# A change to a kernel

A Trainium2 kernel in raw Bass. Each change is traced through the code before it is run; then its result is given, and at the end why.

## The inputs

From the reference program:

~~~python
kernel_name = 'mk_decoder_postln_d2_seqx_r4_c7c674'
~~~

The reference program's inputs, by name, type and shape:

~~~text
x: float32 [2, 1024, 256]
ctx_1024: float32 [2, 64, 256]
mask_1x1xSxS2_fk1: float32 [1, 1, 1024, 64]
L0_attn_Wq: float32 [256, 256]
L0_attn_bq: float32 [256]
L0_attn_Wk: float32 [256, 256]
L0_attn_bk: float32 [256]
L0_attn_Wv: float32 [256, 256]
L0_attn_bv: float32 [256]
L0_attn_Wo: float32 [256, 256]
L0_attn_bo: float32 [256]
L0_xattn_wq_w: float32 [256, 256]
L0_xattn_wk_w: float32 [256, 256]
L0_xattn_wv_w: float32 [256, 256]
L0_xattn_dense_w: float32 [256, 256]
L0_xattn_wq_b: float32 [256]
L0_xattn_wk_b: float32 [256]
L0_xattn_wv_b: float32 [256]
L0_xattn_dense_b: float32 [256]
L0_ffn_weight: float32 [256, 256]
L0_ffn_bias: float32 [256]
L0_ffn_delta_w: float32 [256, 8]
L0_ffn_delta_act: float32 [1]
L1_attn_Wq: float32 [256, 1024]
L1_attn_bq: float32 [1024]
L1_attn_Wk: float32 [256, 256]
L1_attn_bk: float32 [256]
L1_attn_Wv: float32 [256, 256]
L1_attn_bv: float32 [256]
L1_attn_Wo: float32 [1024, 256]
L1_attn_bo: float32 [256]
L1_xattn_Wk: float32 [256, 256]
L1_xattn_bk: float32 [256]
L1_xattn_Wv: float32 [256, 256]
L1_xattn_bv: float32 [256]
L1_xattn_Wo: float32 [256, 256]
L1_xattn_bo: float32 [256]
L1_ffn_ln_gamma: float32 [256]
L1_ffn_ln_beta: float32 [256]
L1_ffn_router_w: float32 [8, 256]
L1_ffn_gate_up_w: float32 [8, 1024, 256]
L1_ffn_down_w: float32 [8, 256, 512]
~~~

## The kernel

This version passes the check below. Parts that the changes do not touch are left out, as marked.

~~~python
from contextlib import ExitStack, contextmanager
import numpy as np
import concourse.bass as bass
from concourse import mybir
F32 = mybir.dt.float32
F32R = mybir.dt.float32r
BF16 = mybir.dt.bfloat16
I32 = mybir.dt.int32
U32 = mybir.dt.uint32
ALU = mybir.AluOpType
ACT = mybir.ActivationFunctionType
AX = mybir.AxisListType
P = 128
BATCH, SEQ, D = 2, 1024, 256
N = BATCH * SEQ
TILES = N // P
SEQ_TILES = SEQ // P
KD = D // P
BANK = 512
WIDE = 2 * BANK
CHUNK = 64
GROUPS = WIDE // CHUNK
CTX = 64
HEADS = 16
DEPTH = D // HEADS
HALF_HEADS = HEADS // KD
NQ, NKV, HD = 16, 4, 64
QBLK = 32
NBLK = D // QBLK
EXPERTS, FF = 8, 512
KF = FF // P
LN_EPS = 1e-5
UNROLL = 2
SLOT_TILES = 2 * N // P + EXPERTS - 1
def need(engine, sem, count):
    if isinstance(count, int) and count <= 0:
        return
    engine.wait_ge(sem, count)
def apart(engine, waits_done):
    engine.sem_inc(waits_done, 1)
class Chain:
    def __init__(self, engine, sem, turn, steps):
        self.engine, self.sem, self.base, self.steps, self.n = engine, sem, turn * steps, steps, 0
    def __call__(self, instruction):
        self.n += 1
        instruction.then_inc(self.sem, 1)
        self.engine.wait_ge(self.sem, self.base + self.n)
    def end(self):
        assert self.n == self.steps, self.n
# ... lines 50 to 52 left out
    def take(t, turn, here):
        tiles = [t - lag if here(lag) else None for lag in range(depth + 1)]
        step(*tiles, turn % UNROLL) if turns else step(*tiles)
# ... lines 56 to 62 left out
class Core:
    def __init__(self, nc, ctx, dram, out):
# ... lines 65 to 70 left out
        self.ps = ctx.enter_context(nc.psum_tensor("ps", [P, 8 * BANK], F32))
# ... lines 72 to 78 left out
    def sb(self, ctx, name, shape, dtype=F32):
        return ctx.enter_context(self.nc.sbuf_tensor(name, shape, dtype))
    def sem(self, name):
        semaphore = self.sem_ctx.enter_context(self.nc.semaphore(name))
        self.stage_sems.append(semaphore)
        return semaphore
    @contextmanager
    def stage(self):
        with ExitStack() as ctx:
            self.sem_ctx, self.stage_sems = ctx, []
            yield ctx
            self.clear(self.stage_sems)
        self.sem_ctx = self.ctx
    def clear(self, semaphores):
        with self.nc.Block() as block:
            @block.gpsimd
            def _(pool):
                for semaphore in semaphores:
                    pool.sem_clear(semaphore)
class Tail:
    VARIANCE_STEPS = 2
# ... lines 100 to 114 left out
    def begin(self, bias_row, xt_bank, last=False):
        self.bias_row, self.last = bias_row, last
        self.xt = xt_bank[:, D:2 * D].rearrange("p (k t) -> p k t", k=KD)
        self.base += TILES
    def pool_residual(self, pool, u):
        nc = self.core.nc
        nc.gpsimd.tensor_tensor(self.resid[:], self.core.x_nat[:, u, :], self.bias_row, ALU.add).then_inc(self.resid_ready, 1)
    def pool_rstd(self, pool, u):
        nc = self.core.nc
        pool.wait_ge(self.var_ready, self.base + u + 1)
        nc.gpsimd.tensor_tensor(self.rstd[:], self.var_eps[:], self.core.neg_half[:], ALU.pow).then_inc(self.rstd_ready, 1)
    def pool_store(self, pool, u):
        nc = self.core.nc
        pool.wait_ge(self.xn_ready, self.base + u + 1)
        apart(pool, self.core.pool_waited)
        nc.gpsimd.tensor_copy(self.core.x_nat[:, u, :], self.xn[:]).then_inc(self.xn_stored, 1)
# ... lines 131 to 143 left out
    def dve_normalise(self, dve, u):
        nc = self.core.nc
        dve.wait_ge(self.rstd_ready, self.base + u + 1)
        if not self.last:
            need(dve, self.xt_ready, self.base + u)
        need(dve, self.xn_stored, self.base + u)
        nc.vector.tensor_scalar(self.xn[:], self.z[:], self.mv[:, 0:1], self.rstd[:, 0:1],
                                ALU.subtract, ALU.mult).then_inc(self.xn_ready, 1)
    def pe_output_free(self, pe, u):
        need(pe, self.y_read, self.base + u)
    def pe_transpose(self, pe, u):
        nc = self.core.nc
        pe.wait_ge(self.xn_ready, self.base + u + 1)
        need(pe, self.xt_copied, self.base + u)
        for k in range(KD):
            last = nc.tensor.transpose(self.xt[:, k, :], self.xn[:, k * P:(k + 1) * P], self.core.ident[:])
        last.then_inc(self.xt_ready, 1)
    def act_store_transposed(self, act, u):
        nc = self.core.nc
        act.wait_ge(self.xt_ready, self.base + u + 1)
        nc.scalar.copy(self.core.x_tr[:, :, bass.ds(u * P, P)], self.xt).then_inc(self.xt_copied, 1)
def stage_constants(core):
    nc = core.nc
    with nc.Block() as block:
        @block.gpsimd
        def _(pool):
            nc.gpsimd.memset(core.neg_half[:], -0.5).then_inc(core.consts_ready, 1)
            nc.gpsimd.memset(core.ident[:], 0.0).then_inc(core.ident_step, 1)
            pool.wait_ge(core.ident_step, 1)
            nc.gpsimd.affine_select(out=core.ident[:], in_=core.ident[:], compare_op=ALU.not_equal, fill=1.0, base=0,
                                    pattern=[[-1, P]], channel_multiplier=1).then_inc(core.consts_ready, 1)
            pool.wait_ge(core.consts_ready, 2)
def stage_chunk_attention(core, mx, prefetch):
    nc, dram = core.nc, core.dram
    x_tr = core.x_tr
    with core.stage() as ctx:
# ... lines 180 to 198 left out
        LAGS = 5
# ... lines 200 to 208 left out
        LOADS = 6
        SCALE = float(D) ** -0.5
# ... lines 211 to 215 left out
        def bank_free(engine, g):
            need(engine, proj_copied, g - 3)
# ... lines 218 to 384 left out
    def __init__(self, core, ctx, layer):
        self.pre, self.dram = f"xa{layer}", core.dram
        self.wq, self.wk, self.wv, self.wo = (core.sb(ctx, f"{self.pre}_w{c}", [P, KD, D]) for c in "qkvo")
        self.bq, self.bk = (core.sb(ctx, f"{self.pre}_b{c}", [P, KD]) for c in "qk")
        self.bv_row, self.bo_row = (core.sb(ctx, f"{self.pre}_b{c}_row", [P, D]) for c in "vo")
        self.ctx_tr = core.sb(ctx, f"{self.pre}_ctx_tr", [P, KD, BATCH * CTX])
        self.mask = core.sb(ctx, f"{self.pre}_mask", [P, SEQ_TILES, CTX]) if layer == 1 else None
        self.loaded = core.sem(f"{self.pre}_loaded")
        self.loads = 9 + (layer == 1)
    def load(self, sp):
        pre, dram = self.pre, self.dram
        for dst, name in ((self.wk, "wk"), (self.wv, "wv"), (self.wq, "wq"), (self.wo, "wo")):
            sp.dma_start(dst[:], dram[f"{pre}_{name}"].rearrange("(k p) n -> p k n", p=P)).then_inc(self.loaded, 16)
        sp.dma_start(self.ctx_tr[:], dram["ctx_tr"].rearrange("(k p) c -> p k c", p=P)).then_inc(self.loaded, 16)
        for dst, name in ((self.bq, "bq"), (self.bk, "bk"), (self.bv_row, "bv_row"), (self.bo_row, "bo_row")):
            sp.dma_start(dst[:], dram[f"{pre}_{name}"]).then_inc(self.loaded, 16)
        if self.mask is not None:
            sp.dma_start(self.mask[:], dram["mask"].rearrange("(n p) c -> p n c", p=P)).then_inc(self.loaded, 16)
def stage_cross_attention(core, layer, weights):
# ... lines 404 to 406 left out
    PAIRS = HEADS // 2
    with core.stage() as ctx:
# ... lines 409 to 432 left out
        LAGS = 5
        def sem(name):
            return core.sem(f"{pre}_{name}")
# ... lines 436 to 444 left out
        SCORE_SCALE = 1.0 / float(np.float32(np.sqrt(np.float32(DEPTH))))
# ... lines 446 to 461 left out
                def step(t, u1, u2, u3, u4, u5):
                    if u4 is not None:
                        tail.pool_rstd(pool, u4)
                    if u3 is not None:
                        tail.pool_residual(pool, u3)
                    if u4 is not None:
                        tail.pool_store(pool, u4)
# ... lines 469 to 631 left out
class Quantizer:
    MAGIC = 1.5 * 2.0 ** 23 * 0.5
    def __init__(self, nc, link, x, scaled, bits, amax, power, inverse, scale, blocks, out):
        self.nc, self.link, self.x, self.scaled, self.bits, self.out = nc, link, x, scaled, bits, out
        self.amax, self.power, self.inverse, self.scale = amax, power, inverse, scale
        self.grouped = [P, blocks, QBLK]
    @staticmethod
    def by_block(ap):
        return ap.rearrange("p (b i) -> p b i", i=QBLK)
    def block_scales(self):
        v, link, amax, power = self.nc.vector, self.link, self.amax, self.power
        link(v.tensor_reduce(amax, self.by_block(self.x), AX.X, ALU.max, apply_absolute_value=True))
        link(v.tensor_scalar(amax, amax, 1e-30, None, ALU.max))
        link(v.tensor_scalar(power.bitcast(U32), amax.bitcast(U32), 0x7F800000, None, ALU.bitwise_and))
        link(v.tensor_scalar(power, power, 0.25, None, ALU.mult))
        link(v.tensor_tensor(self.inverse, power, self.scale, ALU.mult))
        link(v.reciprocal(self.inverse, self.inverse))
    def scale_values(self):
        v, link, scaled = self.nc.vector, self.link, self.scaled
        link(v.tensor_tensor(self.by_block(scaled), self.by_block(self.x), self.inverse.unsqueeze(2).to_broadcast(self.grouped), ALU.mult))
        link(v.tensor_scalar(scaled, scaled, 6.0, -6.0, ALU.min, ALU.max))
    def find_steps(self):
        v, link = self.nc.vector, self.link
        link(v.tensor_scalar(self.bits.bitcast(U32), self.scaled.bitcast(U32), 0x7F800000, None, ALU.bitwise_and))
        link(v.tensor_scalar(self.bits, self.bits, 1.0, None, ALU.max))
    def round_values(self):
        v, link = self.nc.vector, self.link
        link(v.scalar_tensor_tensor(self.scaled, self.bits, self.MAGIC, self.scaled, ALU.mult, ALU.add))
        link(v.scalar_tensor_tensor(self.scaled, self.bits, -self.MAGIC, self.scaled, ALU.mult, ALU.add))
        return v.tensor_tensor(self.by_block(self.out), self.by_block(self.scaled), self.power.unsqueeze(2).to_broadcast(self.grouped), ALU.mult)
class MxWeights:
    PARTS = 3
    STEPS = 14
    BLOCKS = KD * NBLK
# ... lines 666 to 674 left out
    def begin(self, ctx):
        core = self.core
        self.w, self.scaled, self.rounded, self.rest = (core.sb(ctx, f"mx_w{n}", [P, KD, D]) for n in ("", "_scaled", "_rounded", "_rest"))
        self.delta, self.two = (core.sb(ctx, f"mx_{n}", [P, self.BLOCKS + 1]) for n in ("delta", "two"))
        self.amax, self.power, self.inverse, self.factor = (core.sb(ctx, f"mx_w_{n}", [P, self.BLOCKS])
                                                            for n in ("amax", "power", "inverse", "factor"))
    def load(self, sp):
        dram = self.core.dram
        sp.dma_start(self.delta[:], dram["mx_delta"]).then_inc(self.loaded, 16)
        sp.dma_start(self.w[:], dram["mx_w"].rearrange("(o p) i -> p o i", p=P)).then_inc(self.loaded, 16)
        sp.dma_start(self.bias_row[:], dram["mx_bias_row"]).then_inc(self.loaded, 16)
    def pool_tweak(self, pool):
        nc = self.core.nc
        nc.gpsimd.memset(self.two[:], 2.0).then_inc(self.two_ready, 1)
        pool.wait_ge(self.two_ready, 1)
        pool.wait_ge(self.halved, 1)
        nc.gpsimd.tensor_tensor(self.tweak[:], self.two[:], self.delta[:], ALU.pow).then_inc(self.tweak_ready, 1)
    def act_tanh(self, act):
        act.wait_ge(self.loaded, 16 * self.loads)
        self.core.nc.scalar.activation(self.delta[:], self.delta[:], ACT.Tanh, scale=4.0).then_inc(self.tanh_ready, 1)
# ... lines 695 to 701 left out
        def flat(ap):
            return ap.rearrange("p o i -> p (o i)")
# ... lines 704 to 714 left out
    def pe_transpose(self, pe):
        nc = self.core.nc
        pe.wait_ge(self.core.consts_ready, 2)
        pe.wait_ge(self.step, self.STEPS + 1)
        for o in range(KD):
            for k in range(KD):
                last = nc.tensor.transpose(self.core.ps_q[:, k * D + o * P:k * D + (o + 1) * P], self.rounded[:, o, k * P:(k + 1) * P],
                                           self.core.ident[:])
        last.then_inc(self.tr_ready, 1)
    def dve_split(self, dve):
        nc = self.core.nc
        dve.wait_ge(self.tr_ready, 1)
        w_tr = self.core.ps_q[:, 0:KD * D].rearrange("p (k o) -> p k o", k=KD)
        link = Chain(dve, self.parts_ready, 0, self.PARTS)
        link(nc.vector.tensor_copy(self.parts[:, 0], w_tr))
        link(nc.vector.tensor_tensor(self.rest[:], w_tr, self.parts[:, 0], ALU.subtract))
        link(nc.vector.tensor_copy(self.parts[:, 1], self.rest[:]))
        nc.vector.tensor_tensor(self.parts[:, 2], self.rest[:], self.parts[:, 1], ALU.subtract).then_inc(self.parts_ready, 1)
        link.end()
def stage_mxfp4(core, weights):
    nc, dram = core.nc, core.dram
    BATCH_TILES = 4
    FREE = BATCH_TILES * D
    QSTEPS = 12
    PARTS = weights.PARTS
    with core.stage() as ctx:
        x_scaled = core.sb(ctx, "mx_x_scaled", [P, FREE])
        bits = core.sb(ctx, "mx_bits", [P, FREE])
        amax = core.sb(ctx, "mx_amax", [P, BATCH_TILES * NBLK])
        power = core.sb(ctx, "mx_power", [P, BATCH_TILES * NBLK])
        inverse = core.sb(ctx, "mx_inverse", [P, BATCH_TILES * NBLK])
        x_q = core.sb(ctx, "mx_x_q", [P, TILES, D], BF16)
        xq_tr = core.sb(ctx, "mx_xq_tr", [P, KD, P], BF16)
        ident_bf = core.sb(ctx, "mx_ident", [P, P], BF16)
        tail = core.tail
        tail.begin(weights.bias_row[:], core.ps_ct)
        LAGS = 3
        def sem(name):
            return core.sem(f"mx_{name}")
        ident_ready = sem("ident_ready")
        x_step, xq_ready = sem("x_step"), sem("xq_ready")
        xq_tr_ready, xq_tr_copied = sem("xq_tr_ready"), sem("xq_tr_copied")
        xq_psum = core.ps_c[:, 0:P].bitcast(BF16).rearrange("p (k t) -> p k t", k=KD)
        with nc.Block() as block:
            @block.gpsimd
            def _(pool):
                def step(t, u1, u2, u3):
                    if u2 is not None:
                        tail.pool_rstd(pool, u2)
                    if u1 is not None:
                        tail.pool_residual(pool, u1)
                    if u2 is not None:
                        tail.pool_store(pool, u2)
                lagged(pool, TILES, LAGS, step)
            @block.scalar
            def _(act):
                def step(t, u1, u2, u3):
                    if u3 is not None:
                        tail.act_store_transposed(act, u3)
                    if t is not None:
                        act.wait_ge(xq_tr_ready, t + 1)
                        need(act, tail.y_ready, tail.base + t)
                        nc.scalar.copy(xq_tr[:], xq_psum).then_inc(xq_tr_copied, 1)
                lagged(act, TILES, LAGS, step)
            @block.tensor
            def _(pe):
                pe.wait_ge(ident_ready, 1)
                pe.wait_ge(weights.parts_ready, PARTS + 1)
                def step(t, u1, u2, u3):
                    if u3 is not None:
                        tail.pe_transpose(pe, u3)
                    if u1 is not None:
                        pe.wait_ge(xq_tr_copied, u1 + 1)
                        tail.pe_output_free(pe, u1)
                        for k in range(KD):
                            for part in range(PARTS):
                                last = nc.tensor.matmul(tail.y, xq_tr[:, k, :], weights.parts[:, part, k, :],
                                                        start=(k == 0 and part == 0), stop=(k == KD - 1 and part == PARTS - 1))
                        last.then_inc(tail.y_ready, 1)
                    if t is not None:
                        pe.wait_ge(xq_ready, t // BATCH_TILES + 1)
                        need(pe, xq_tr_copied, t)
                        for k in range(KD):
                            last = nc.tensor.transpose(xq_psum[:, k, :], x_q[:, t, k * P:(k + 1) * P], ident_bf[:])
                        last.then_inc(xq_tr_ready, 1)
                lagged(pe, TILES, LAGS, step)
            @block.vector
            def _(dve):
                dve.wait_ge(core.consts_ready, 2)
                nc.vector.tensor_copy(ident_bf[:], core.ident[:]).then_inc(ident_ready, 1)
                dve.wait_ge(core.x_loaded, 16)
                dve.wait_ge(weights.tweak_ready, 1)
                blocks = BATCH_TILES * NBLK
                def quantizer_of(g):
                    tiles = slice(g * BATCH_TILES, (g + 1) * BATCH_TILES)
                    return Quantizer(nc, Chain(dve, x_step, g, QSTEPS), core.x_nat[:, tiles, :].rearrange("p n d -> p (n d)"), x_scaled[:],
                                     bits[:], amax[:], power[:], inverse[:], weights.tweak[:, KD * NBLK:].to_broadcast([P, blocks]), blocks,
                                     x_q[:, tiles, :].rearrange("p n d -> p (n d)"))
                for g in range(TILES // BATCH_TILES + 1):
                    quantizer = quantizer_of(g) if g < TILES // BATCH_TILES else None
                    parts = () if quantizer is None else (quantizer.block_scales, quantizer.scale_values, quantizer.find_steps)
                    for i in range(BATCH_TILES):
                        u = (g - 1) * BATCH_TILES + i
                        if g >= 1:
                            tail.dve_variance(dve, u)
                        if i < len(parts):
                            parts[i]()
                        elif quantizer is not None:
                            quantizer.round_values().then_inc(xq_ready, 1)
                            quantizer.link.end()
                        if g >= 1:
                            tail.dve_normalise(dve, u)
class CausalWeights:
    def __init__(self, core, ctx):
        self.dram = core.dram
        self.wq = core.sb(ctx, "ga_wq", [P, KD, NQ * HD])
        self.wk, self.wv = (core.sb(ctx, f"ga_w{c}", [P, KD, NKV * HD]) for c in "kv")
        self.wo = core.sb(ctx, "ga_wo", [P, NQ * HD // P, D])
        self.bq = core.sb(ctx, "ga_bq", [P, NQ * HD // P])
        self.bk, self.bv = (core.sb(ctx, f"ga_b{c}", [P, NKV * HD // P]) for c in "kv")
        self.bo_row = core.sb(ctx, "ga_bo_row", [P, D])
        self.cos, self.sin = (core.sb(ctx, f"ga_{c}", [P, SEQ]) for c in ("cos", "sin"))
        self.row_mask = core.sb(ctx, "ga_row_mask", [2 * NQ // NKV, NQ // NKV])
        self.one_rows = core.sb(ctx, "ga_one_rows", [P, NKV])
        self.loaded = core.sem("ga_loaded")
        self.loads = 12
    def load(self, sp):
        dram = self.dram
        for dst, name in ((self.wk, "wk"), (self.wv, "wv"), (self.wq, "wq"), (self.wo, "wo")):
            sp.dma_start(dst[:], dram[f"ga_{name}"].rearrange("(k p) n -> p k n", p=P)).then_inc(self.loaded, 16)
        for dst, name in ((self.bq, "bq"), (self.bk, "bk"), (self.bv, "bv"), (self.bo_row, "bo_row"), (self.cos, "cos"),
                          (self.sin, "sin"), (self.row_mask, "row_mask"), (self.one_rows, "one_rows")):
            sp.dma_start(dst[:], dram[f"ga_{name}"]).then_inc(self.loaded, 16)
def stage_causal_attention(core, weights):
    nc, dram = core.nc, core.dram
    x_tr = core.x_tr
    R = NQ // NKV
    PAIRS = NKV // 2
    QT = NQ * HD // P
    GROUP_COUNT = SEQ_TILES * NKV
    ROPE_HALF = HD // 2
    PIECE = BANK // P
    LEAD = 2
    STEPS = range(-LEAD, GROUP_COUNT + 4)
    Q_BUFFERS = 3
    SPLIT_LAG = 3
    EARLY_MAXIMA = 2
    ROWS = 2 * R
    MASKED = -1e30
    K_SCALE = HD ** -0.5
    def half(kv):
        own = slice((kv % 2) * HD, (kv % 2 + 1) * HD)
        other = slice((1 - kv % 2) * HD, (2 - kv % 2) * HD)
        return own, other
    def blocks(m):
        return m // NKV + 1
    def exists(m):
        return 0 <= m < GROUP_COUNT
    first_block = [sum(blocks(i) for i in range(m)) for m in range(GROUP_COUNT + 1)]
    parts = [-(-blocks(m) * P // BANK) for m in range(GROUP_COUNT)]
    def maxima(m):
        units = []
        for part in range(parts[m]):
            k0, k1 = part * BANK, min((part + 1) * BANK, blocks(m) * P)
            heads = min(R, 1 << (BANK // (k1 - k0)).bit_length() - 1)
            units += [(h, heads, part, k0, k1) for h in range(0, R, heads)]
        return units
    first_max = [sum(len(maxima(i)) for i in range(m)) for m in range(GROUP_COUNT + 1)]
    K_PIECES, V_PIECES = 2 * PAIRS, 2 * PAIRS
    def q_tile(m):
        j, turn = divmod(m, NKV)
        return j + 2 if turn == 0 and 0 <= j < SEQ_TILES - 2 else None
    def q_piece(m):
        if q_tile(m) is not None:
            return q_tile(m), 1
        return (q_tile(m + 1), 0) if q_tile(m + 1) is not None else None
    uses = [("k", i) for i in range(K_PIECES)] + [("q", j, i) for j in range(2) for i in range(2)] + [("v", i) for i in range(V_PIECES)]
    FIRST_USES = len(uses)
    for m in STEPS:
        if exists(m + 1):
            uses.append(("rows", m))
        if q_piece(m) is not None:
            uses.append(("q", *q_piece(m)))
    use = dict((key, i) for i, key in enumerate(uses))
    with core.stage() as ctx:
        wq, wk, wv, wo, bq, bk, bv = (weights.wq, weights.wk, weights.wv, weights.wo, weights.bq, weights.bk, weights.bv)
        cos, sin, row_mask, one_rows, loaded, LOADS = (weights.cos, weights.sin, weights.row_mask, weights.one_rows, weights.loaded,
                                                       weights.loads)
        bk_scaled = core.sb(ctx, "ga_bk_scaled", [P, PAIRS])
        raw = [core.sb(ctx, f"ga_raw{i}", [P, SEQ]) for i in range(2)]
        swapped = [core.sb(ctx, f"ga_swapped{i}", [P, SEQ]) for i in range(2)]
        turned = [core.sb(ctx, f"ga_turned{i}", [P, SEQ]) for i in range(2)]
        k_hi = core.sb(ctx, "ga_k_hi", [P, NKV, SEQ], F32R)
        k_lo_ones = core.sb(ctx, "ga_k_lo_ones", [P, NKV, SEQ], F32R)
        v_ones = core.sb(ctx, "ga_v_ones", [P, SEQ_TILES, NKV, 2 * HD])
        q = [core.sb(ctx, f"ga_q{i}", [P, NKV, R, P], F32R) for i in range(Q_BUFFERS)]
        q_rows = [core.sb(ctx, f"ga_q_rows{i}", [P, R, P], F32R) for i in range(2)]
        top = core.sb(ctx, "ga_top", [P, R, SEQ // BANK])
        neg_top = core.sb(ctx, "ga_neg_top", [P, R])
        top_parts = core.sb(ctx, "ga_top_parts", [P, R, 2])
        e = [core.sb(ctx, f"ga_e{i}", [P, R, P]) for i in range(3)]
        sums = core.sb(ctx, "ga_sums", [P, BANK])
        recip = core.sb(ctx, "ga_recip", [P, BANK // QBLK])
        recip_rows = core.sb(ctx, "ga_recip_rows", [P, BANK])
        att = [core.sb(ctx, f"ga_att{i}", [P, QT, P]) for i in range(2)]
        v_tr = [buffer[:].rearrange("p g t -> p (g t)") for buffer in att]
        ident_bf = core.sb(ctx, "ga_ident", [P, P], BF16)
        mask_q, mask_k = (core.sb(ctx, f"ga_mask_{c}", [P, P], BF16) for c in "qk")
        tail = core.tail
        tail.begin(weights.bo_row[:], core.ps_y)
        ps_top = [core.ps[:, i * BANK:(i + 1) * BANK] for i in (0, 1)]
        ps_score = [core.ps[:, i * BANK:(i + 1) * BANK] for i in (2, 3)]
        ps_att = [core.ps[:, i * BANK:(i + 1) * BANK] for i in (4, 6)]
        ps_piece = core.ps[:, 5 * BANK:6 * BANK]
        ps_first = [ps_piece, ps_att[1]]
        def bank_of(key):
            return ps_first[use[key] % 2 if use[key] < FIRST_USES else 0]
        ps_v = [core.ps[:, i * BANK:(i + 1) * BANK] for i in (2, 3, 4, 7)]
        def sem(name):
            return core.sem(f"ga_{name}")
        masks_step, masks_ready, bias_scaled = sem("masks_step"), sem("masks_ready"), sem("bias_scaled")
        def tail_tile(m):
            j, turn = divmod(m, NKV)
            return j - 1 if turn == 1 and 1 <= j <= SEQ_TILES else None
        per_sequence = dict((name, sem(name)) for name in (
            "bank_ready", "bank_read", "raw_ready", "swap_done0", "swap_done1", "rope_step", "cos_done", "sin_done", "turned_ready", "hi_ready",
            "lo_ready", "v_tr_ready", "v_copied", "max_ready", "max_done", "parts_ready", "q_rows_ready", "score_ready",
            "e_ready", "e_used", "att_done", "dve_step"))
        s = per_sequence
        JOBS = PAIRS + SEQ_TILES
        SWAP_DMAS = 16 * P // ROPE_HALF
        def swap_done(r):
            return s[f"swap_done{r % 2}"], SWAP_DMAS * (r // 2 + 1)
        with nc.Block() as block:
            @block.vector
            def _(dve):
                nc.vector.memset(v_ones[:], 1.0).then_inc(masks_ready, 1)
                dve.wait_ge(core.consts_ready, 2)
                nc.vector.tensor_copy(ident_bf[:], core.ident[:]).then_inc(masks_ready, 1)
                dve.wait_ge(loaded, 16 * LOADS)
                nc.vector.tensor_scalar_mul(bk_scaled[:], bk[:], K_SCALE).then_inc(bias_scaled, 1)
                nc.vector.tensor_copy(k_lo_ones[:], one_rows[:].unsqueeze(2).to_broadcast([P, NKV, SEQ])).then_inc(masks_ready, 1)
                for buffer in q_rows:
                    nc.vector.memset(buffer[:].bitcast(F32), 0.0).then_inc(masks_ready, 1)
            @block.gpsimd
            def _(pool):
                nc.gpsimd.memset(mask_q[:], 0.0).then_inc(masks_step, 1)
                nc.gpsimd.memset(mask_k[:], 0.0).then_inc(masks_step, 1)
                pool.wait_ge(masks_step, 2)
                nc.gpsimd.affine_select(out=mask_q[:], in_=mask_q[:], compare_op=ALU.is_ge, fill=MASKED, base=0,
                                        pattern=[[-1, P]], channel_multiplier=1).then_inc(masks_ready, 1)
                nc.gpsimd.affine_select(out=mask_k[:], in_=mask_k[:], compare_op=ALU.is_ge, fill=MASKED, base=0,
                                        pattern=[[1, P]], channel_multiplier=-1).then_inc(masks_ready, 1)
        with nc.Fori(0, BATCH) as b:
            with nc.Block() as block:
                @block.sync
                def _(sp):
                    for r in range(JOBS):
                        sp.wait_ge(s["raw_ready"], 2 * (r + 1))
                        need(sp, s["sin_done"], r - 1)
                        for i in range(P // ROPE_HALF):
                            sp.dma_start(swapped[r % 2][i * ROPE_HALF:(i + 1) * ROPE_HALF, :],
                                         raw[r % 2][(i ^ 1) * ROPE_HALF:((i ^ 1) + 1) * ROPE_HALF, :]).then_inc(swap_done(r)[0], 16)
                    for r in (JOBS - 2, JOBS - 1):
                        sp.wait_ge(*swap_done(r))
                @block.tensor
                def _(pe):
                    pe.wait_ge(loaded, 16 * LOADS)
                    pe.wait_ge(masks_ready, 7)
                    def take_bank(key):
                        need(pe, s["bank_read"], use[key])
                    def project(key, w, tiles, start, width):
                        bank = bank_of(key)
                        if use[key] < FIRST_USES:
                            need(pe, s["bank_read"], use[key] - 1)
                        else:
                            take_bank(key)
                        for i, g in enumerate(tiles):
                            for k in range(KD):
                                last = nc.tensor.matmul(bank[:, i * width:(i + 1) * width], w[:, k, g * P:(g + 1) * P],
                                                        x_tr[:, k, bass.ds(b * SEQ + start, width)], start=(k == 0), stop=(k == KD - 1))
                        last.then_inc(s["bank_ready"], 1)
                    def project_q(j, i):
                        project(("q", j, i), wq, range(i * PIECE, (i + 1) * PIECE), j * P, P)
                    def project_all(kind, w):
                        for c in range(PAIRS):
                            for n in range(2):
                                project((kind, 2 * c + n), w, [c], n * BANK, BANK)
                    project_all("k", wk)
                    for j in range(2):
                        for i in range(2):
# ... lines 1006 to 1019 left out
                        unit = first_max[m] + w
                        if w == 0 and kv == 0:
                            pe.wait_ge(s["hi_ready"], PAIRS + j + 1)
                            pe.wait_ge(s["lo_ready"], PAIRS + j + 1)
                        need(pe, s["max_done"], unit - 1)
                        ps = ps_top[unit % 2][:, 0:heads * (k1 - k0)].rearrange("p (h k) -> p h k", h=heads)
                        diagonal = k1 == blocks(m) * P
                        for i in range(heads):
                            queries = q[j % Q_BUFFERS][:, kv, h0 + i, :]
                            nc.tensor.matmul(ps[:, i, :], queries, k_hi[:, kv, k0:k1], start=True, stop=False)
                            last = nc.tensor.matmul(ps[:, i, :], queries[own], k_lo_ones[own, kv, k0:k1], start=False, stop=not diagonal)
                            if diagonal:
                                last = nc.tensor.matmul(ps[:, i, k1 - k0 - P:], ident_bf[:], mask_q[:], start=False, stop=True)
                        last.then_inc(s["max_ready"], 1)
                    def score_block(m, kb):
                        j, kv = divmod(m, NKV)
                        own, _ = half(kv)
                        unit = first_block[m] + kb
                        keys = slice(kb * P, (kb + 1) * P)
                        need(pe, s["e_ready"], unit - 1)
                        if unit == 0:
                            pe.wait_ge(s["v_copied"], 2 * PAIRS)
                        if kb == 0:
                            pe.wait_ge(s["q_rows_ready"], m + 1)
                            pe.wait_ge(s["bank_read"], use["rows", m - 1] + 1)
                        ps = ps_score[unit % 2].rearrange("p (h t) -> p h t", h=R)
                        nc.tensor.matmul(ps, k_hi[:, kv, keys], q[j % Q_BUFFERS][:, kv], start=True, stop=False)
                        diagonal = kb == j
                        last = nc.tensor.matmul(ps, k_lo_ones[:, kv, keys], q_rows[m % 2][:], start=False, stop=not diagonal)
                        if diagonal:
                            last = nc.tensor.matmul(ps, ident_bf[:], mask_k[:].unsqueeze(1).to_broadcast([P, R, P]),
                                                    start=False, stop=True)
                        last.then_inc(s["score_ready"], 1)
                    def weigh_values(m, kb):
                        kv = m % NKV
                        unit = first_block[m] + kb
                        if kb == 0:
                            need(pe, s["att_done"], m - 1)
                        pe.wait_ge(s["e_ready"], unit + 1)
                        nc.tensor.matmul(ps_att[m % 2].rearrange("p (h t) -> p h t", h=R), v_ones[:, kb, kv, :], e[unit % 3][:],
                                         start=(kb == 0), stop=(kb == blocks(m) - 1)).then_inc(s["e_used"], 1)
                    for m in STEPS:
                        u = tail_tile(m)
                        if u is not None:
                            pe.wait_ge(s["att_done"], NKV * (u + 1))
                            need(pe, tail.xt_copied, tail.base + b * SEQ_TILES + u)
                            for g in range(QT):
                                last = nc.tensor.matmul(tail.y, att[u % 2][:, g, :], wo[:, g, :], start=(g == 0), stop=(g == QT - 1))
                            last.then_inc(tail.y_ready, 1)
                        count = blocks(m) if exists(m) else 1
                        units = len(maxima(m + LEAD)) if exists(m + LEAD) else 0
                        for kb in range(count):
                            if exists(m):
                                score_block(m, kb)
                            if kb == 0 and exists(m + 1):
                                pe.wait_ge(s["parts_ready"], m + LEAD)
                                take_bank(("rows", m))
                                nc.tensor.transpose(ps_piece[0:ROWS, 0:P], top_parts[:].rearrange("p h i -> p (h i)"),
                                                    core.ident[:]).then_inc(s["bank_ready"], 1)
                            for w in range(units * kb // count, units * (kb + 1) // count):
                                max_scores(m + LEAD, w)
                            if exists(m) and kb >= 1:
                                weigh_values(m, kb - 1)
                        if q_piece(m) is not None:
                            project_q(*q_piece(m))
                        if exists(m):
                            weigh_values(m, count - 1)
                        if tail_tile(m - 2) is not None:
                            tail.pe_transpose(pe, b * SEQ_TILES + tail_tile(m - 2))
                @block.scalar
                def _(act):
                    act.wait_ge(loaded, 16 * LOADS)
                    act.wait_ge(bias_scaled, 1)
                    def copy_q(j, i):
                        r = PAIRS + j
                        act.wait_ge(s["bank_ready"], use["q", j, i] + 1)
                        need(act, s["cos_done"], r - 1)
                        act.wait_ge(*swap_done(r - 2))
                        for g in range(PIECE):
                            t = i * PIECE + g
                            last = nc.scalar.activation(raw[r % 2][:, t * P:(t + 1) * P], bank_of(("q", j, i))[:, g * P:(g + 1) * P], ACT.Identity,
                                                        bias=bq[:, t:t + 1])
                        last.then_inc(s["bank_read"], 1)
                        act.wait_ge(s["bank_read"], use["q", j, i] + 1)
                        act.sem_inc(s["raw_ready"], 1)
                    def split_high_k(c):
                        act.wait_ge(s["sin_done"], c + 1)
                        for kv in (2 * c, 2 * c + 1):
                            own, other = half(kv)
                            nc.scalar.copy(k_hi[own, kv, :], turned[c][own, :])
                            last = nc.scalar.copy(k_hi[other, kv, :], turned[c][own, :])
                        last.then_inc(s["hi_ready"], 1)
                    def split_high_q(j):
                        act.wait_ge(s["sin_done"], PAIRS + j + 1)
                        if j >= Q_BUFFERS:
                            act.wait_ge(s["score_ready"], first_block[NKV * (j - Q_BUFFERS + 1)])
                        for lane in range(2):
                            own, _ = half(lane)
                            last = nc.scalar.copy(q[j % Q_BUFFERS][own].rearrange("p (c i) r t -> p c i (r t)", i=2)[:, :, lane, :],
                                                  turned[j % 2][own, :].rearrange("p (c n) -> p c n", c=PAIRS))
                        last.then_inc(s["hi_ready"], 1)
                    def copy_piece(key, to, **scaled):
                        act.wait_ge(s["bank_ready"], use[key] + 1)
                        nc.scalar.activation(to, bank_of(key), ACT.Identity, **scaled).then_inc(s["bank_read"], 1)
                    for c in range(PAIRS):
                        for n in range(2):
                            copy_piece(("k", 2 * c + n), raw[c % 2][:, n * BANK:(n + 1) * BANK], bias=bk_scaled[:, c:c + 1], scale=K_SCALE)
                            act.wait_ge(s["bank_read"], use["k", 2 * c + n] + 1)
                            act.sem_inc(s["raw_ready"], 1)
                    copy_q(0, 0)
                    copy_q(0, 1)
                    split_high_k(0)
                    copy_q(1, 0)
                    copy_q(1, 1)
                    split_high_k(1)
                    for c in range(PAIRS):
                        for n in range(2):
                            copy_piece(("v", 2 * c + n), v_tr[c][:, n * BANK:(n + 1) * BANK], bias=bv[:, c:c + 1])
                        if c == 0:
                            split_high_q(0)
                    for i in range(2 * PAIRS):
                        c, t0 = i // 2, (i % 2) * PIECE
                        act.wait_ge(s["v_tr_ready"], i + 1)
                        ps = ps_v[i].rearrange("p (t f) -> p t f", t=PIECE)
                        nc.scalar.copy(v_ones[:, t0:t0 + PIECE, 2 * c, 0:HD], ps[:, :, 0:HD])
                        nc.scalar.copy(v_ones[:, t0:t0 + PIECE, 2 * c + 1, HD:2 * HD], ps[:, :, HD:2 * HD]).then_inc(s["v_copied"], 1)
                    split_high_q(1)
                    def place_q(m):
                        j, kv = divmod(m, NKV)
                        own, _ = half(kv)
                        need(act, s["score_ready"], first_block[m - 1] if m >= 2 else 0)
                        act.wait_ge(s["hi_ready"], PAIRS + j + 1)
                        nc.scalar.copy(q_rows[m % 2][own], q[j % Q_BUFFERS][own, kv].bitcast(F32)).then_inc(s["q_rows_ready"], 1)
                    for m in STEPS:
                        if exists(m):
                            for kb in range(blocks(m)):
                                unit = first_block[m] + kb
                                act.wait_ge(s["score_ready"], unit + 1)
                                need(act, s["e_used"], unit - 2)
                                nc.scalar.activation(e[unit % 3][:].rearrange("p h t -> p (h t)"), ps_score[unit % 2],
                                                     ACT.Exp).then_inc(s["e_ready"], 1)
                                if kb == 0 and exists(m + 1):
                                    place_q(m + 1)
                        elif m == -1:
                            place_q(0)
                        if q_piece(m) is not None:
                            copy_q(*q_piece(m))
                        if q_tile(m - SPLIT_LAG) is not None:
                            split_high_q(q_tile(m - SPLIT_LAG))
                        if tail_tile(m - 2) is not None:
                            tail.act_store_transposed(act, b * SEQ_TILES + tail_tile(m - 2))
                def turn_features(engine, ops, link, r):
                    tokens = slice(0, SEQ) if r < PAIRS else slice((r - PAIRS) * P, (r - PAIRS + 1) * P)
                    copies = SEQ // (tokens.stop - tokens.start)
                    shape = [P, copies, tokens.stop - tokens.start]
                    def table(ap):
                        return ap[:, tokens].unsqueeze(1).to_broadcast(shape)
                    def wide(ap):
                        return ap[:].rearrange("p (g t) -> p g t", g=copies)
                    engine.wait_ge(s["raw_ready"], 2 * (r + 1))
                    need(engine, s["hi_ready"], r - 1)
                    need(engine, s["lo_ready"], r - 1)
                    ops.tensor_tensor(wide(turned[r % 2]), wide(raw[r % 2]), table(cos), ALU.mult).then_inc(s["cos_done"], 1)
                    engine.wait_ge(*swap_done(r))
                    link(ops.tensor_tensor(wide(swapped[r % 2]), wide(swapped[r % 2]), table(sin), ALU.mult))
                    engine.wait_ge(s["cos_done"], r + 1)
                    ops.tensor_tensor(turned[r % 2][:], turned[r % 2][:], swapped[r % 2][:], ALU.add).then_inc(s["sin_done"], 1)
                def split_low_q(engine, ops, link, j):
                    engine.wait_ge(s["hi_ready"], PAIRS + j + 1)
                    engine.wait_ge(s["lo_ready"], PAIRS + j)
                    for lane in range(2):
                        own, other = half(lane)
                        def of_lane(rows):
                            return q[j % Q_BUFFERS][rows].rearrange("p (c i) r t -> p c i (r t)", i=2)[:, :, lane, :]
                        link(ops.tensor_tensor(of_lane(other), turned[j % 2][own, :].rearrange("p (c n) -> p c n", c=PAIRS),
                                               of_lane(own).bitcast(F32), ALU.subtract))
                    engine.sem_inc(s["lo_ready"], 1)
                @block.gpsimd
                def _(pool):
                    pool.wait_ge(loaded, 16 * LOADS)
                    link = Chain(pool, s["rope_step"], 0, 0)
                    turn_features(pool, nc.gpsimd, link, PAIRS + 1)
                    split_low_q(pool, nc.gpsimd, link, 1)
                    for m in STEPS:
                        if q_tile(m) is not None:
                            turn_features(pool, nc.gpsimd, link, PAIRS + q_tile(m))
                        if q_tile(m - SPLIT_LAG) is not None:
                            if m >= NKV:
                                pool.wait_ge(tail.xn_stored, tail.base + b * SEQ_TILES + m // NKV)
                            split_low_q(pool, nc.gpsimd, link, q_tile(m - SPLIT_LAG))
                        u = tail_tile(m)
                        if u is not None:
                            tail.pool_residual(pool, b * SEQ_TILES + u)
                            tail.pool_rstd(pool, b * SEQ_TILES + u)
                            tail.pool_store(pool, b * SEQ_TILES + u)
                @block.vector
                def _(dve):
                    dve.wait_ge(masks_ready, 7)
                    link = Chain(dve, s["dve_step"], 0, 0)
                    dve.wait_ge(loaded, 16 * LOADS)
                    def split_low_k(c):
                        dve.wait_ge(s["hi_ready"], c + 1)
                        for kv in (2 * c, 2 * c + 1):
                            own, _ = half(kv)
                            last = nc.vector.tensor_tensor(k_lo_ones[own, kv, :], turned[c][own, :], k_hi[own, kv, :].bitcast(F32), ALU.subtract)
                        last.then_inc(s["lo_ready"], 1)
                    def find_maximum(m, w):
                        h0, heads, part, k0, k1 = maxima(m)[w]
                        unit = first_max[m] + w
                        dve.wait_ge(s["max_ready"], unit + 1)
                        nc.vector.reduce_max(top[:, h0:h0 + heads, part],
                                             ps_top[unit % 2][:, 0:heads * (k1 - k0)].rearrange("p (h k) -> p h k", h=heads),
                                             AX.X).then_inc(s["max_done"], 1)
                    def finish_maxima(m):
                        dve.wait_ge(s["max_done"], first_max[m + 1])
                        link(nc.vector.tensor_reduce(neg_top[:], top[:, :, 0:parts[m]], AX.X, ALU.max, negate=True))
                        if m >= 1:
                            dve.wait_ge(s["bank_ready"], use["rows", m - 2] + 1)
                        link(nc.vector.tensor_copy(top_parts[:, :, 0].bitcast(F32R), neg_top[:]))
                        nc.vector.tensor_tensor(top_parts[:, :, 1], neg_top[:], top_parts[:, :, 0], ALU.subtract).then_inc(s["parts_ready"], 1)
                    def place_rows(m):
                        dve.wait_ge(s["bank_ready"], use["rows", m - 1] + 1)
                        need(dve, s["score_ready"], first_block[m - 1] if m >= 2 else 0)
                        _, other = half(m)
                        nc.vector.tensor_tensor(q_rows[m % 2][other.start:other.start + ROWS],
                                                ps_piece[0:ROWS, 0:P].unsqueeze(1).to_broadcast([ROWS, R, P]),
                                                row_mask[:].unsqueeze(2).to_broadcast([ROWS, R, P]), ALU.mult).then_inc(s["bank_read"], 1)
                    def normalise(m):
                        j, kv = divmod(m, NKV)
                        own, other = half(kv)
                        dve.wait_ge(s["e_used"], first_block[m + 1])
                        link(nc.vector.transpose(sums[own, :], ps_att[m % 2][other, :]))
                        link(nc.vector.reciprocal(recip[own, :], sums[own, :].rearrange("p (c i) -> p c i", i=QBLK)[:, :, 0]))
                        link(nc.vector.tensor_copy(sums[own, :].rearrange("p (c i) -> p c i", i=QBLK),
                                                   recip[own, :].unsqueeze(2).to_broadcast([HD, BANK // QBLK, QBLK])))
                        link(nc.vector.transpose(recip_rows[own, :], sums[own, :]))
                        if kv == 0 and j >= 2:
                            dve.wait_ge(tail.y_ready, tail.base + b * SEQ_TILES + j - 1)
                            apart(dve, core.dve_waited)
                        nc.vector.tensor_tensor(att[j % 2][own, kv // 2 * R:(kv // 2 + 1) * R, :].rearrange("p r t -> p (r t)"),
                                                ps_att[m % 2][own, :], recip_rows[own, :], ALU.mult).then_inc(s["att_done"], 1)
                    turn_features(dve, nc.vector, link, 0)
                    turn_features(dve, nc.vector, link, 1)
                    split_low_k(0)
                    turn_features(dve, nc.vector, link, PAIRS)
                    split_low_k(1)
                    split_low_q(dve, nc.vector, link, 0)
                    for m in STEPS:
                        if exists(m + 1):
                            place_rows(m + 1)
                        if exists(m + LEAD):
                            for w in range(min(EARLY_MAXIMA, len(maxima(m + LEAD)))):
                                find_maximum(m + LEAD, w)
                        if exists(m - 1):
                            normalise(m - 1)
                        if exists(m + LEAD):
                            for w in range(EARLY_MAXIMA, len(maxima(m + LEAD))):
                                find_maximum(m + LEAD, w)
                            finish_maxima(m + LEAD)
                        if tail_tile(m) is not None:
                            tail.dve_variance(dve, b * SEQ_TILES + tail_tile(m))
                        if tail_tile(m - 1) is not None:
                            tail.dve_normalise(dve, b * SEQ_TILES + tail_tile(m - 1))
            core.clear(per_sequence.values())
class ExpertWeights:
    def __init__(self, core, ctx):
        self.gate_up = core.sb(ctx, "ex_gate_up", [P, EXPERTS, KD, 2 * FF])
        self.down = core.sb(ctx, "ex_down", [P, EXPERTS, KF, D])
        self.loaded = core.sem("ex_weights_loaded")
        self.LOADS = 2
        nc, dram = core.nc, core.dram
        with nc.Block() as block:
            @block.sync
            def _(sp):
                sp.dma_start(self.gate_up[:], dram["ex_gate_up"].rearrange("e (k p) n -> p e k n", p=P)).then_inc(self.loaded, 16)
                sp.dma_start(self.down[:], dram["ex_down"].rearrange("e (k p) n -> p e k n", p=P)).then_inc(self.loaded, 16)
def stage_experts(core, weights):
    nc, dram = core.nc, core.dram
    xn = core.x_tr[:].rearrange("p k (h d) -> p (k h) d", d=D)
    ROUTES = TILES * EXPERTS
    SLOT_COLUMNS = SLOT_TILES + SLOT_TILES % 2
    GROUP = 2
    BATCHED = BANK // D
    GROUPS_OF_TILES = TILES // GROUP
    with core.stage() as ctx:
        scratch = core.sb(ctx, "ex_scratch", [P, TILES, D])
        router = core.sb(ctx, "ex_router", [P, KD, EXPERTS])
        gamma_row, beta_row = (core.sb(ctx, f"ex_{n}_row", [P, D]) for n in ("gamma", "beta"))
        stats = core.sb(ctx, "ex_stats", [P, TILES, 6])
        mv = core.sb(ctx, "ex_mv", [P, TILES, 2])
        var_eps, rstd, neg_mean, offset = (core.sb(ctx, f"ex_{n}", [P, TILES]) for n in ("var_eps", "rstd", "neg_mean", "offset"))
        xn_tr = [core.sb(ctx, f"ex_xn_tr{i}", [P, BATCHED, KD, P]) for i in range(2)]
        logits, probs = (core.sb(ctx, f"ex_{n}", [P, TILES, EXPERTS]) for n in ("logits", "probs"))
        order = core.sb(ctx, "ex_order", [P, EXPERTS])
# ... lines 1314 to 1318 left out
        before = core.sb(ctx, "ex_before", [P, P], BF16)
# ... lines 1320 to 1345 left out
        xn_rows = nc.dram_tensor("xn_rows", (N, D), F32).ap()
        choice_rows = nc.dram_tensor("choice_rows", (2 * N + P, D), F32).ap()
        def sem(name):
            return core.sem(f"ex_{name}")
# ... lines 1350 to 1365 left out
        LOADS, MASKS = 3, 7
# ... lines 1367 to 1372 left out
        def of_tiles(value):
            return value.unsqueeze(2).to_broadcast([P, TILES, SLOT_COLUMNS])
# ... lines 1375 to 1456 left out
            def _(act):
                for n in range(TILES // BATCHED):
                    act.wait_ge(xn_tr_ready, n + 1)
                    need(act, logits_ready, n - 1)
                    nc.scalar.copy(xn_tr[n % 2][:], ps_xn[n % 2].rearrange("p (i k t) -> p i k t", i=BATCHED, k=KD)).then_inc(xn_tr_copied, 1)
                act.wait_ge(shifted_ready, 1)
                nc.scalar.activation(probs[:], logits[:], ACT.Exp).then_inc(exp_ready, 1)
# ... lines 1464 to 1529 left out
                def one_hot(out, index, iota, width):
                    shape = [P, TILES, width]
                    return nc.vector.tensor_tensor(out, index.unsqueeze(2).to_broadcast(shape),
                                                   iota[:].unsqueeze(1).to_broadcast(shape), ALU.is_equal)
# ... lines 1534 to 1558 left out
                def column(index, s):
                    return index[:, s:s + 1] if isinstance(s, int) else index[:, bass.ds(s, 1)]
# ... lines 1561 to 1587 left out
                def expert_of(s):
                    return pe.value_load(expert[0:1, s:s + 1] if isinstance(s, int) else expert[0:1, bass.ds(s, 1)],
                                         min_val=0, max_val=EXPERTS - 1)
# ... lines 1591 to 1654 left out
                def finish(g):
                    tiles = slice(g * GROUP, (g + 1) * GROUP)
                    pool.wait_ge(var_ready, g + 1)
                    nc.gpsimd.tensor_tensor(rstd[:, tiles], var_eps[:, tiles], core.neg_half[:].to_broadcast([P, GROUP]),
                                            ALU.pow).then_inc(rstd_ready, 1)
                    pool.wait_ge(rstd_ready, g + 2)
                    nc.gpsimd.tensor_tensor(offset[:, tiles], neg_mean[:, tiles], rstd[:, tiles], ALU.mult).then_inc(offset_ready, 1)
# ... lines 1662 to 1685 left out
            def _(act):
                for g in range(GROUPS_OF_TILES):
                    act.wait_ge(offset_ready, g + 1)
                    for t in range(g * GROUP, (g + 1) * GROUP):
                        last = nc.scalar.activation(xn[:, t, :], core.x_nat[:, t, :], ACT.Identity, bias=offset[:, t:t + 1],
                                                    scale=rstd[:, t:t + 1])
                    last.then_inc(final_ready, 1)
# ... lines 1693 to 1721 left out
def kernel(**inputs):
# ... lines 1723 to 1727 left out
    def column(b):
        return b.reshape(-1, P).T
    def row(b):
        return _np.broadcast_to(b, (P, b.shape[-1]))
    def pair_heads(w, axis):
        parts = w.shape[:axis] + (NKV // 2, 2, NQ // NKV, HD) + w.shape[axis + 1:]
        return _np.swapaxes(w.reshape(parts), axis + 1, axis + 2).reshape(w.shape)
    frequency = _np.float32(1.0) / _np.float32(10000.0) ** (_np.arange(0, HD, 2, dtype=_np.float32) / _np.float32(HD))
    angle = _np.tile(frequency, 2 * P // HD)[:, None] * _np.arange(SEQ, dtype=_np.float32)[None, :]
# ... lines 1737 to 1769 left out
    for name, value in laid.items():
        value = _np.ascontiguousarray(value)
        arrays[f"in_{name}"] = value
        dram[name] = nc.dram_tensor(f"in_{name}", value.shape, _mybir.dt.from_np(value.dtype), kind="ExternalInput").ap()
    out = nc.dram_tensor("out", (N, D), _mybir.dt.float32, kind="ExternalOutput").ap()
# ... lines 1775 to 1778 left out
~~~

## The check

Each version is built for the chip and then run in the instruction-level simulator with its race detector on. The run must end, and the outputs must be finite and agree with the reference within bounds. A version can fail by a data race, a semaphore race, a deadlock, NaN or inf, wrong values, a read of memory that it has not written, or a refusal by the build. The simulator fills memory that was never written with NaN and refuses most reads of bytes that still belong to an earlier tile.

## Change 1, to the kernel above

~~~diff
--- before.py
+++ after.py
@@ -857,7 +857,7 @@
     LEAD = 2
     STEPS = range(-LEAD, GROUP_COUNT + 4)
     Q_BUFFERS = 3
-    SPLIT_LAG = 3
+    SPLIT_LAG = 2
     EARLY_MAXIMA = 2
     ROWS = 2 * R
     MASKED = -1e30
@@ -1162,10 +1162,10 @@
                                     place_q(m + 1)
                         elif m == -1:
                             place_q(0)
+                        if q_tile(m - SPLIT_LAG) is not None:
+                            split_high_q(q_tile(m - SPLIT_LAG))
                         if q_piece(m) is not None:
                             copy_q(*q_piece(m))
-                        if q_tile(m - SPLIT_LAG) is not None:
-                            split_high_q(q_tile(m - SPLIT_LAG))
                         if tail_tile(m - 2) is not None:
                             tail.act_store_transposed(act, b * SEQ_TILES + tail_tile(m - 2))
                 def turn_features(engine, ops, link, r):
~~~

### Trace

1. The diff in order.
 - Hunk 1: `SPLIT_LAG` goes from 3 to 2. The scalar and gpsimd blocks of the causal stage read it, through `q_tile(m - SPLIT_LAG)`. Touched: `q[0..2]`, `turned[0..1]`, semaphores `hi_ready`, `lo_ready`, `sin_done`, `score_ready`, `rope_step`, and the `tail.xn_stored` wait.
 - Hunk 2: in the scalar loop, `split_high_q` moves ahead of `copy_q` within a step.

2. Which steps change? `q_tile(m)` is j+2 for m=4j, j=0..5. The split of tile j+2 was at 4j+3 and is now at 4j+2: m=2 (tile 2), 6 (tile 3), 14 (tile 5), 22 (tile 7). `copy_q` runs at 4j-1 (piece 0) and 4j (piece 1): -1, 0, 3, 4, ..., 19, 20. In the new program no step holds both a split and a `copy_q`, so the swap alone changes nothing. At lag 3 they did share steps such as m=3: `copy_q(3, 0)` preceded the split of tile 2, and now follows it.

3. Gpsimd stream. The old order for j was `turn_features` at 4j, residual/rstd/store of u=j-1 at 4j+1, nothing at 4j+2, `split_low_q(j+2)` at 4j+3. Nothing lay between, so the issued sequence stays the same. The wait `tail.base + b * SEQ_TILES + m // NKV` uses 6//4=1 where it used 7//4=1; at m=22, 5 as with 23. `if m >= NKV` is false for 2 and 3 alike. Is the awaited store issued beforehand? For m=6, `pool_store` of u=0 is at m=5, giving count 1. The Pool program is therefore unchanged instruction for instruction.

4. Can the earlier scalar split overwrite live queries? Tile jq writes `q[jq % 3]`, last used by tile jq-3. For jq=3, m=6: `act.wait_ge(s["score_ready"], first_block[NKV * (j - Q_BUFFERS + 1)])` gives first_block[4]=4, all four scores of tile 0. For jq=5, m=14: first_block[12]=4+8+12=24, all of tiles 0 to 2. For jq=7, m=22: first_block[20]=60, tiles 0 to 4. Maxima matmuls of those tiles precede their scores on PE, and matmuls complete in program order. `place_q` reads on ACT lead through `q_rows_ready` to the score matmuls being awaited. Tile 2 has no such wait, but buffer 2 has no earlier user in its iteration; the previous iteration's user, tile 5, was finished before the loop body's block ended and `core.clear` ran.

5. Is `turned[jq % 2]` ready? `act.wait_ge(s["sin_done"], PAIRS + j + 1)` for jq=2 is 5: r=0,1,2 by DVE, r=3 and r=4 by Pool. That fifth increment is on Pool's final add for tile 2. The buffer's next writer, tile jq+2, waits `hi_ready` and `lo_ready` at r-1, which includes both splits of tile jq.

6. Can ACT now block in a cycle? At m=6 ACT waits for Pool's `turn_features` of tile 3, in Pool step 4. It needs raw pieces from ACT steps 3 and 4, both before step 6, and the swap DMAs: `raw_ready` 12 and `sin_done` 4. It also needs `hi_ready` 4, from the pre-loop split of tile 1, and `lo_ready` 4. Before it Pool runs `split_low_q(2)`, needing `hi_ready` 5 from ACT step 2, now earlier. A middle trip, m=14 (tile 5): Pool step 12 follows the store of u=1 at step 9, which needs DVE's `dve_normalise` at DVE step 10. That step needs e of group 9, maxima of group 12 (tile 3, split at ACT step 6), and rows produced by PE step 10. PE step 10 needs `place_q(10)` from ACT step 9. Everything lies before ACT step 14. At m=22 the same distances hold: Pool step 20, DVE step 18. No edge returns to an ACT item after the split. The body of `dve_variance` is left out, but its call position is unchanged.

7. Could moving past `copy_q(3, 0)` disturb counts? Its waits are `bank_ready`, `cos_done` 4, `swap_done` and `bank_read`, none produced by the split in the wrong direction. `bank_read` order follows PE's `take_bank`, unchanged. `hi_ready` has ACT alone as incrementer, still tiles 0,1,2,... in order. Earlier values only help `max_scores` for tile jq, first needed at PE step 4jq-2 (m=6 for tile 2), and `place_q`, whose threshold names its tile. `lo_ready` keeps its order through `lo_ready` at PAIRS+j.

8. Low-half write: Pool's `split_low_q` writes `q[other]` only after `hi_ready` PAIRS+jq+1, hence after ACT's `score_ready` wait, so old readers are finished there too. Shapes, operands and space do not move.

9. Weighing: the riskiest access is the earlier overwrite of `q[j % Q_BUFFERS]`, closed by the `score_ready` wait on first_block; the earlier stall on `sin_done` has no return edge. The forecast is a pass.

Verdict before the run: it passes the check (chance of passing: 95 in 100).

### Result

The version passed the check.

## Why change 1 passed

A near version deadlocked:

~~~text
DeadlockException: Deadlock detected!
simulate(): machine quiescent with 17 timeline(s) still parked — deadlock:
  Core 0: PL waits for an instruction of its own.
  The program has branches, so an instruction said to be still to come may never run.
  Core 0: PL is stuck at I-6134 (EventSemaphore, just before kernel.py:1194): tail_xn_stored (Sem111) is 48 and must be >= 49. PL I-6151 (TensorCopy, kernel.py:130) would add 1, but comes 8 instructions after this wait, on the same engine; 15 more instructions would add to it.
[cut]
~~~

From that version to this one:

~~~diff
--- before.py
+++ after.py
@@ -858,5 +858,5 @@
     STEPS = range(-LEAD, GROUP_COUNT + 4)
     Q_BUFFERS = 3
-    SPLIT_LAG = 1
+    SPLIT_LAG = 2
     EARLY_MAXIMA = 2
     ROWS = 2 * R
@@ -1163,8 +1163,8 @@
                         elif m == -1:
                             place_q(0)
+                        if q_tile(m - SPLIT_LAG) is not None:
+                            split_high_q(q_tile(m - SPLIT_LAG))
                         if q_piece(m) is not None:
                             copy_q(*q_piece(m))
-                        if q_tile(m - SPLIT_LAG) is not None:
-                            split_high_q(q_tile(m - SPLIT_LAG))
                         if tail_tile(m - 2) is not None:
                             tail.act_store_transposed(act, b * SEQ_TILES + tail_tile(m - 2))
~~~

The tightest place is on Pool. Before a split in a step with `m >= NKV`, it runs `pool.wait_ge(tail.xn_stored, tail.base + b * SEQ_TILES + m // NKV)`, and only Pool's own `pool_store` raises that semaphore. The store for tile u=0 is issued in step 5, since `tail_tile(5)` is 0, and within a step it stands after the split.

With `SPLIT_LAG = 2` the split of tile 3 falls in step 6. There 6 // 4 = 1, and the single store asked for was issued in step 5. Later splits, at steps 10, 14, 18 and 22, ask for 2, 3, 4 and 5 stores, and the stores at steps 9, 13, 17 and 21 come first.

With `SPLIT_LAG = 1` the same split falls in step 5 and also asks for 1, ahead of that step's store. The message shows this: `tail_xn_stored` is 48 and must reach 49, and the TensorCopy that would add 1 comes 8 instructions later on the same engine. The values fit a base of 48 with b=0.

The rule comes from the code and the message: an engine cannot pass a wait whose only increment it issues later itself. The exchange of `split_high_q` and `copy_q` is inert, because no step holds both at either lag. The near version on a chip: not run.

The trace in hindsight. The forecast was right. Step 3 decided it: it asked whether the awaited store is issued beforehand, and placed the store of u=0 at m=5 before the split at m=6, with 6//4=1 and 5 at m=22. Step 9 ranked the overwrite of `q[j % Q_BUFFERS]` as riskiest; that risk is real and its thresholds 4, 24 and 60 recount correctly, but the near version's run shows the `xn_stored` order of step 3 as the edge that breaks one lag lower. Step 6 relied on the place of the `dve_variance` call, whose body is left out, and step 7 on `max_scores`, partly left out. The pass settles, for the simulator, step 6's doubt about a cycle through `sin_done`.

To carry over. When a lag constant moves a block that waits on a count raised by the same engine, evaluate the wait's target at the new step and check that the increment it needs is issued before it, including the order within that step.
